# A change to a kernel

A Trainium2 kernel in raw Bass. Each change is traced through the code before it is run; then its result is given, and at the end why.

## The inputs

From the reference program:

~~~python
kernel_name = 'mk_adj_resnorm_d4_adj_r2_b09a2d'
~~~

The reference program's inputs, by name, type and shape:

~~~text
x: float32 [1354, 128]
adj: float32 [1354, 1354]
L0_gnn_Wq: float32 [1024, 128]
L0_gnn_Wk: float32 [1024, 128]
L0_gnn_Wv: float32 [1024, 128]
L0_gnn_Wo: float32 [128, 1024]
L1_gnn_W: float32 [128, 128]
L1_gnn_b: float32 [128]
L2_gnn_kernel: float32 [128, 128]
L2_gnn_bias: float32 [128]
L3_gnn_v_node_feats: float32 [4096, 128]
L3_gnn_uv_W1: float32 [128, 128]
L3_gnn_uv_b1: float32 [128]
L3_gnn_uv_W2: float32 [128, 128]
L3_gnn_uv_b2: float32 [128]
L3_gnn_uv_W3: float32 [128, 128]
L3_gnn_uv_b3: float32 [128]
L3_gnn_vu_W1: float32 [128, 128]
L3_gnn_vu_b1: float32 [128]
L3_gnn_vu_W2: float32 [128, 128]
L3_gnn_vu_b2: float32 [128]
L3_gnn_vu_W3: float32 [128, 128]
L3_gnn_vu_b3: float32 [128]
~~~

## The kernel

This version passes the check below. Parts that the changes do not touch are left out, as marked.

~~~python
from contextlib import ExitStack
import concourse.bass as bass
from concourse import mybir
F32 = mybir.dt.float32
BF16 = mybir.dt.bfloat16
ALU = mybir.AluOpType
ACT = mybir.ActivationFunctionType
AX = mybir.AxisListType
N = 1354
D = 128
H = 8
P = 128
T = -(-N // P)
NPAD = T * P
KROWS = -(-N // T)
NKEYS = [KROWS if t < N - T * (KROWS - 1) else KROWS - 1 for t in range(T)]
RP = [min(P, N - P * i) for i in range(T)]
G = N * D
SCALE = float(D) ** -0.5
EPS = 1e-5
HG = 4
NG = D // HG
CW = [452, 452, 450]
C0 = [0, 452, 904]
MW = 452
M0 = [0, 451, 902]
# ... lines 27 to 33 stand in the diff
MAXROWS = ZROWS + PARTS
ALLROWS = MAXROWS + PARTS
V1 = H + 1
RING = 6
# ... lines 38 to 57 stand in the diff
PROPS = [("x", (0,), "silu"), ("out", (0,), "silu"), ("x", (1,), "relu"),
         ("x", UV, "leaky"), ("out", VU, "leaky"), ("out", UV, "leaky"), ("out", VU, "leaky"), ("out", UV, "leaky")]
# ... lines 60 to 62 left out
def build(nc, x, adj, wqkv, wo, weights, biases, out):
    ctx = ExitStack()
    with ctx:
        def sem(name):
            return ctx.enter_context(nc.semaphore(name))
        def sb(name, shape, dt):
# ... lines 69 to 87 stand in the diff
        avg = sb("avg", [P, P], F32)
        EBSZ = MULS * 452
        QSZ, KSZ = 2 * HG * NPAD // 2, 2 * HG * N // 2
        RSZ = RING * HG * 452
        arena = sb("arena", [P, EBSZ + QSZ + KSZ + RSZ], F32)
        EB0, Q0, K0, R0 = 0, EBSZ, EBSZ + QSZ, EBSZ + QSZ + KSZ
        def carve(at, shape, rows=P, dt=F32):
            size = 1
            for n in shape:
                size *= n
            words = size if dt == F32 else size // 2
            v = arena[0:rows, at:at + words]
            if dt != F32:
                v = v.bitcast(dt)
            if len(shape) == 1:
                return v
            names = "abcd"[: len(shape)]
            return v.rearrange(f"p ({' '.join(names)}) -> p {' '.join(names)}",
                               **{k: n for k, n in zip(names, shape)})
        ebias = carve(EB0, [MULS, 452])
        q_sb = carve(Q0, [2, HG, NPAD], P, BF16)
        k_sb = carve(K0, [2, HG, N], P, BF16)
        ring = carve(R0, [RING, HG, 452])
        x_nat = carve(EB0, [T, D])
# ... lines 112 to 122 stand in the diff
        rsum = [carve(at + P * i, [P]) for i in range(2)]; at += 2 * P
        z_sb = carve(at, [N]); at += N
        mid = [carve(at + N * i, [N]) for i in range(2)]; at += 2 * N
        leak = carve(at, [N]); at += N
        out_sb = carve(at, [NPAD]); at += NPAD
# ... lines 128 to 138 stand in the diff
        wt_ready = sem("wt_ready")
        wt_read = sem("wt_read")
# ... lines 141 to 152 left out
        brow_step = sem("brow_step")
        brow_copied = sem("brow_copied")
        bb_ready = sem("bb_ready")
        eb_sum = sem("eb_sum")
        eb_ready = sem("eb_ready")
# ... lines 158 to 164 stand in the diff
        split_step = sem("split_step")
        st_ready = sem("st_ready")
        exps_done = sem("exps_done")
        adds_done = sem("adds_done")
        sbexp_done = sem("sbexp_done")
        mults_done = sem("mults_done")
# ... lines 171 to 176 stand in the diff
        ot_ready = sem("ot_ready")
        ot_read = sem("ot_read")
# ... lines 179 to 195 left out
        block = ctx.enter_context(nc.Block())
        N_ADJ = 3
# ... lines 198 to 215 stand in the diff
                sp.dma_start(adj_nat[i % 2][0:RP[i], 0:N], adj[P * i:P * i + RP[i], :]).then_inc(adj_loaded[i % 2], 16)
            for i in range(2):
                load_adj(i)
            for i in range(T):
                r = RP[i]
# ... lines 221 to 232 left out
            def load_qk(g, par):
                for b in range(PARTS):
                    sp.dma_start(q_sb[24 * b:24 * b + 24, par, :, 0:N],
                                 qk_parts[0].rearrange("k h g -> (k h) g")[:, bass.ds(g * (HG * N), HG * N)]
                                 .rearrange("r (a n) -> r a n", a=HG)).then_inc(qk_loaded[par], 16)
                    for a in range(PARTS):
                        sp.dma_start(k_sb[24 * b + 8 * a:24 * b + 8 * a + 8, par, :, :].rearrange("r a n -> r (a n)"),
                                     qk_parts[1, b, :, bass.ds(g * (HG * N), HG * N)]).then_inc(qk_loaded[par], 16)
            def load_v(g, par):
                src = v_rows[bass.ds(g * (HG * N * V1), HG * N * V1)].rearrange("(a m) -> a m", a=HG)
                full = (KROWS - 1) * T * V1
# ... lines 244 to 253 stand in the diff
                    sp.dma_start(att[:, bass.ds(g * (HG * N) + (a * N + C0[c]), CW[c])],
                                 o_sb[32 * a:32 * a + V1, q % 2, 0:CW[c]]).then_inc(o_stored[q % 2], 16)
            sp.wait_ge(fill, 4)
# ... lines 257 to 259 left out
            load_v(1, 1)
            for i in range(2, T):
# ... lines 262 to 281 stand in the diff
                store(g, NC * par + 2, 2, it * (2 * NC) + (NC * par + 3))
                if more_qk:
                    sp.wait_ge(pv_done, it * (2 * STEPS) + STEPS * (par + 1))
                    load_v(g + 2, par)
            with sp.Fori(0, NG // 2 - 1) as it:
                group(it, 0, True, True)
                group(it, 1, True, True)
            group(NG // 2 - 1, 0, False, True)
# ... lines 290 to 300 stand in the diff
            sp.dma_start(out[full:N, :], nat[KROWS - 1:KROWS, 0, :]).then_inc(out_stored, 16)
            sp.wait_ge(out_stored, 32)
        @block.gpsimd
        def _(pool):
            nc.gpsimd.memset(ident[:], 0.0).then_inc(s_ident, 1)
            pool.wait_ge(s_ident, 1)
            nc.gpsimd.affine_select(out=ident[:], in_=ident[:], compare_op=ALU.not_equal, fill=1.0, base=0,
                                    pattern=[[-1, P]], channel_multiplier=1).then_inc(s_ident, 1)
            for e in range(2 * T):
                r = RP[e // 2]
                pool.wait_ge(rem1_ready, e + 1)
                nc.gpsimd.tensor_copy(parts[e % 2][0:r, 1, :], rem[e % 2][0:r, :]).then_inc(part2_ready, 1)
# ... lines 313 to 320 stand in the diff
                for u in range(2 * STEPS):
                    if kind(u) == MUL:
# ... lines 323 to 338 stand in the diff
                    s = 3 * i + w
                    src = ps[0:r, 2 * (s % 4):2 * (s % 4) + 2, :].rearrange("p b n -> p (b n)")
# ... lines 341 to 356 left out
            for i in range(T):
                for b, (t0, nt) in enumerate(TB):
                    n = N_ADJ * i + b
                    act.wait_ge(adjt_ready, n + 1)
                    nc.scalar.activation(adjT[0:KROWS, t0:t0 + nt, P * i:P * i + RP[i]],
                                         ps[0:KROWS, n % 6, :].rearrange("p (t n) -> p t n", n=P)[:, 0:nt, 0:RP[i]],
                                         ACT.Copy).then_inc(adjt_read, 1)
            for m in range(MULS):
                act.wait_ge(eb_sum, m + 1)
                s = [s for s in range(STEPS) if kind(s) == MUL][m]
                e = ebias[0:NKEYS[s % T], m, 0:CW[s // T]]
# ... lines 368 to 389 stand in the diff
                act.wait_ge(o_stored[q % 2], it * (64 * NC) + (64 * (q // 2) + 16))
                nc.scalar.activation(o_sb[0:96 + V1, q % 2, 0:CW[q % NC]], ps[0:96 + V1, PV_BANK, 0:CW[q % NC]],
                                     ACT.Copy).then_inc(o_copied, 1)
# ... lines 393 to 396 left out
            def body(it, last):
                for xx in range(2 * STEPS):
# ... lines 399 to 401 left out
                    if u < 2 * STEPS or not last:
                        exps(it, u)
                    if u - 1 < 2 * STEPS or not last:
                        sbexps(it, u - 1)
# ... lines 406 to 411 stand in the diff
                    act.wait_ge(ot_ready, n + 1)
                    nc.scalar.activation(oT[:, 4 * b:4 * b + 4, P * i:P * i + RP[i]],
                                         ps[:, n % 6, :].rearrange("p (h n) -> p h n", n=P)[:, :, 0:RP[i]],
                                         ACT.Copy).then_inc(ot_read, 1)
            def norm(k):
                def std(c):
                    act.wait_ge(var_ready, NC * k + c + 1)
                    nc.scalar.activation(sq[:, C0[c]:C0[c] + CW[c]], ps[:, 7, 0:CW[c]], ACT.Sqrt, bias=epst[:]).then_inc(std_ready, 1)
# ... lines 420 to 455 left out
        def _(dve):
            def third(e):
                r = RP[e // 2]
                dve.wait_ge(part2_ready, e + 1)
                nc.vector.tensor_tensor(parts[e % 2][0:r, 2, :], rem[e % 2][0:r, :], parts[e % 2][0:r, 1, :],
                                        ALU.subtract).then_inc(part3_ready, 1)
            nc.vector.memset(v_out[0][:, :, H:V1], 1.0)
# ... lines 463 to 470 stand in the diff
            nc.vector.memset(k_sb[96:128, :, :, :], 1.0).then_inc(fill, 1)
# ... lines 472 to 480 stand in the diff
                dve.wait_ge(proj_read, 3 * i + w + 1)
                nc.vector.tensor_tensor(rem[e % 2][0:r, :], rem[e % 2][0:r, :], parts[e % 2][0:r, 0, :],
                                        ALU.subtract).then_inc(rem1_ready, 1)
# ... lines 484 to 486 left out
            nc.vector.memset(negmax[:], 0.0).then_inc(pv_clear, 1)
            dve.wait_ge(pv_clear, 1)
            for i in range(T):
                dve.wait_ge(adj_loaded[i % 2], 16 * (i // 2 + 1))
# ... lines 491 to 504 stand in the diff
                c, t = divmod(s, T)
                dve.wait_ge(bb_ready, c + 1)
                nc.vector.scalar_tensor_tensor(out=ebias[0:NKEYS[t], m, 0:CW[c]], in0=adjT[0:NKEYS[t], t, C0[c]:C0[c] + CW[c]],
# ... lines 508 to 574 stand in the diff
                o = o_nat[i % 3]
                if i >= 2:
                    dve.wait_ge(on_ready, i - 1)
                nc.vector.reciprocal(rsum[i % 2][0:r, :], o[0:r, H, :]).then_inc(rsum_ready, 1)
                dve.wait_ge(rsum_ready, i + 1)
                nc.vector.tensor_tensor(o[0:r, 0:H, :], o[0:r, 0:H, :], rsum[i % 2][0:r, :].unsqueeze(1).to_broadcast([r, H, P]),
                                        ALU.mult).then_inc(on_ready, 1)
            def norm(k, layer_chunk):
# ... lines 583 to 588 left out
                for c in range(NC):
                    cs = slice(C0[c], C0[c] + CW[c])
                    y = layer_chunk(c)
                    nc.vector.tensor_tensor(z_sb[:, cs], y, xT[:, cs], ALU.add).then_inc(z_ready, 1)
                for c in range(NC):
                    cs = slice(C0[c], C0[c] + CW[c])
                    dve.wait_ge(mean_ready, NC * k + c + 1)
                    nc.vector.tensor_tensor(cen[:, cs], z_sb[:, cs], ps[:, 5 + c % 2, 0:CW[c]], ALU.subtract).then_inc(cen_ready, 1)
                for c in range(NC):
                    close(c)
            def projected(c):
# ... lines 600 to 606 stand in the diff
            for k, (src, layers, fn) in enumerate(PROPS):
                for st, c in wave(len(layers)):
# ... lines 609 to 611 left out
                    if fn == "leaky":
                        cs = slice(C0[c], C0[c] + CW[c])
                        dst = out_sb if st == len(layers) else mid[st - 1]
                        dve.wait_ge(act_done, dense)
                        nc.vector.scalar_tensor_tensor(out=dst[:, cs], in0=leak[:, cs], scalar=0.01, in1=leak[:, cs],
                                                       op0=ALU.mult, op1=ALU.max).then_inc(leaky_done, 1)
                        lk += 1
                if k in NORM_AFTER:
# ... lines 620 to 622 left out
                    norm(NORM_AFTER[k], lambda c: out_sb[:, C0[c]:C0[c] + CW[c]])
# ... lines 624 to 661 stand in the diff
                    if n >= 6:
                        pe.wait_ge(adjt_read, n - 5)
                    for t in range(t0, t0 + nt):
                        last = nc.tensor.transpose(ps[0:KROWS, n % 6, P * (t - t0):P * (t - t0) + RP[i]], cols[:, t, :],
                                                   ident[0:RP[i], 0:RP[i]])
                    last.then_inc(adjt_ready, 1)
            pe.wait_ge(bmax_ready, T)
            nc.tensor.transpose(ps[:, 6, 0:P], negmax[:], ident[:]).then_inc(brow_ready, 1)
            pe.wait_ge(brow_copied, 16 * PARTS * (1 + 2 * HG))
            pe.wait_ge(adjt_read, N_ADJ * T)
# ... lines 672 to 719 stand in the diff
                    pe.wait_ge(v_loaded[par], it * 32 + 32)
                if t == 0:
                    pe.wait_ge(o_copied, it * (2 * NC) + (u // T + 1))
# ... lines 723 to 761 stand in the diff
                        pe.wait_ge(ot_read, n - 5)
                    for h in range(4):
                        last = nc.tensor.transpose(ps[:, n % 6, P * h:P * h + RP[i]], o_nat[i % 3][0:RP[i], 4 * b + h, :],
# ... lines 765 to 770 stand in the diff
                    last = nc.tensor.matmul(dst, woT[:, h, :], oT[:, h, C0[c]:C0[c] + CW[c]], start=(h == 0), stop=(h == H - 1))
                last.then_inc(y_ready, 1)
# ... lines 773 to 786 left out
            def naturals(k, src):
                cols = src[:, 0:T * KROWS].rearrange("p (m t) -> p t m", t=T)
                for b, (t0, nt) in enumerate(TB):
                    for t in range(t0, t0 + nt):
                        last = nc.tensor.transpose(ps[0:KROWS, 5 + b, P * (t - t0):P * (t - t0) + D], cols[:, t, :], ident[:])
# ... lines 792 to 796 left out
            for k, (src, layers, fn) in enumerate(PROPS):
# ... lines 798 to 804 left out
                for st, c in wave(len(layers)):
                    cs = slice(C0[c], C0[c] + CW[c])
                    if st == 0:
                        if k and c == 0:
                            pe.wait_ge(agg_read, NC * k)
                        for t in range(T):
                            if c == 0 and t in (0, 4, 8):
                                pe.wait_ge(nat_read, NC * k + t // 4 + 1)
                            last = nc.tensor.matmul(ps[:, c, 0:CW[c]], nat[0:KROWS, t, :], adjT[0:KROWS, t, cs],
# ... lines 814 to 833 left out
    before = sum(NC * len(layers) for _, layers, _ in PROPS[:k])
# ... lines 835 to 846 left out
_WEIGHTS = ["L1_gnn_W", "L2_gnn_kernel"] + [f"L3_gnn_{d}_W{i}" for d in ("uv", "vu") for i in (1, 2, 3)]
_BIASES = ["L1_gnn_b", "L2_gnn_bias"] + [f"L3_gnn_{d}_b{i}" for d in ("uv", "vu") for i in (1, 2, 3)]
def kernel(**inputs):
# ... lines 850 to 854 left out
    def arg(name):
        a = np.ascontiguousarray(inputs[name])
        arrays["in_" + name] = a
        return nc.dram_tensor("in_" + name, a.shape, mybir.dt.from_np(a.dtype), kind="ExternalInput").ap()
    x, adj = arg("x"), arg("adj")
    wqkv = [arg("L0_gnn_W" + n) for n in "qkv"]
    wo = arg("L0_gnn_Wo")
    weights = [arg(n) for n in _WEIGHTS]
    biases = [arg(n) for n in _BIASES]
# ... lines 864 to 867 left out
~~~

## The check

Each version is built for the chip and then run in the instruction-level simulator with its race detector on. The run must end, and the outputs must be finite and agree with the reference within bounds. A version can fail by a data race, a semaphore race, a deadlock, NaN or inf, wrong values, a read of memory that it has not written, or a refusal by the build. The simulator fills memory that was never written with NaN and refuses most reads of bytes that still belong to an earlier tile. The race detector takes semaphore waits and drains, with what follows from them, as order. Queue order serves between TensorE's matmuls and transposes, except in the row-tile case below; on another engine it does not order a compute instruction's write after an earlier compute instruction's read, whatever the distance. It also counts as data races, when nothing orders them, two engines on one PSUM bank and 32-partition quadrant, reads included; two matmuls from different row tiles of one tiling mode into one bank and quadrant; and two Pool instructions in which different Q7 cores both read or both write the same 16 partitions, the cores being counted from each operand's start partition. A wait on an engine's compute instruction covers its earlier compute instructions. Most reads of SBUF or PSUM bytes last written under another tensor's name are refused, padding included.

## Change 1, to the kernel above

~~~diff
--- before.py
+++ after.py
@@ -27,7 +27,8 @@
 NC = len(CW)
 STEPS = NC * T
 PAIRS = HG * T * NC // 2
-SLOTS = PAIRS + 1
+BATCHES = [(0, 4), (4, 4), (8, T - 8)]
+SLOTS = PAIRS + len(BATCHES)
 PARTS = 3
 SROWS = PARTS * PARTS * H
 ZROWS = 96
@@ -38,20 +39,55 @@
 LAG = 4
 ACT_LEAD = RING
 DVE_LEAD = RING
-S_FIRST, S_LAST = 2, 30
-ADD, MUL = "a", "m"
-KIND = "".join(ADD if s in (0, 1, 4, 7, 10, 13, 16, 19, 22, 26, 31, 32) else MUL for s in range(STEPS))
-PAIRS_AT = [0] * STEPS
-for _s in range(S_FIRST, S_LAST + 1):
-    _n = S_LAST + 1 - S_FIRST
-    PAIRS_AT[_s] = (_s + 1 - S_FIRST) * PAIRS // _n - (_s - S_FIRST) * PAIRS // _n
-PAIR_FROM = [sum(PAIRS_AT[:s]) for s in range(STEPS)]
+AHEAD = 17
+ADD, MUL, PE = "a", "m", "p"
+KIND = "mammamammammammamammammammamammam"
+assert len(KIND) == STEPS
+A_PAIRS, P_PAIRS = 0, 4
+STEP_PAIRS = {ADD: A_PAIRS, PE: P_PAIRS}
+_fixed = sum(STEP_PAIRS.get(x, 0) for x in KIND)
+_rest = PAIRS - _fixed
+_muls = KIND.count(MUL)
+PAIRS_IN = []
+for _s, _k in enumerate(KIND):
+    _m = KIND[:_s].count(MUL)
+    PAIRS_IN.append(STEP_PAIRS[_k] if _k != MUL else (_m + 1) * _rest // _muls - _m * _rest // _muls)
+PASS_PAIRS = [PAIRS_IN[(w - AHEAD) % STEPS] for w in range(STEPS)]
+PAIR_FROM = [sum(PASS_PAIRS[:w]) for w in range(STEPS + 1)]
+BATCH_END = [next(w for w in range(STEPS + 1) if 2 * PAIR_FROM[w] >= (i + n) * HG * NC) for i, n in BATCHES]
 ADDS = KIND.count(ADD)
+EXPS = STEPS - ADDS
 MULS = KIND.count(MUL)
+PLANS = {ADD: ["0123V", "01P23V", "0P12P3V"], MUL: ["0123V", "01P23V", "0P12P3V", "0P1P2P3V", "0P1P2P3PV"],
+         PE: ["0123V", "01P23V", "0P12P3V", "0P1P2P3V", "0P1P2P3PV"]}
+def slot_of(z):
+    g, w = divmod(z, STEPS)
+    return 0 if z == 0 else SLOTS * g + PAIR_FROM[w] + sum(w > e for e in [0] + BATCH_END[:-1]) - 1
+def batch_before(z):
+    g, w = divmod(z, STEPS)
+    if z and w == 0:
+        return len(BATCHES) * g - 1
+    return len(BATCHES) * g + BATCH_END.index(w) if w in BATCH_END else None
+def plan(u, maxing):
+    p = 9
+    items = []
+    for x in PLANS[kind(u)][PAIRS_IN[u % STEPS]]:
+        if x != "P":
+            items.append(x)
+        elif maxing:
+            p += 1
+            items.append(p)
+    return items
 def adds_before(u):
     return u // STEPS * ADDS + KIND[: u % STEPS].count(ADD)
 def muls_before(u):
     return u // STEPS * MULS + KIND[: u % STEPS].count(MUL)
+def exps_before(u):
+    return u // STEPS * (STEPS - ADDS) + (u % STEPS - KIND[: u % STEPS].count(ADD))
+def slot(u):
+    return u % (2 * STEPS) % RING
+def last_user(u):
+    return next(v for v in range(u - 1, u - 2 * RING - 1, -1) if slot(v) == slot(u))
 def kind(u):
     return KIND[u % STEPS]
 UV, VU = (2, 3, 4), (5, 6, 7)
@@ -69,19 +105,17 @@
             return ctx.enter_context(nc.sbuf_tensor(name, shape, dt))
         qk_parts = nc.dram_tensor("qk_parts", [2, PARTS, H, G], BF16, kind="Internal").ap()
         v_rows = nc.dram_tensor("v_rows", [G * V1], F32, kind="Internal").ap()
+        x_cols = nc.dram_tensor("x_cols", [D, N], F32, kind="Internal").ap()
         att = nc.dram_tensor("att", [V1, G], F32, kind="Internal").ap()
         adjT = sb("adjT", [P, T, N], F32)
-        xT = sb("xT", [P, NPAD], F32)
-        woT = sb("woT", [P, H, D], F32)
-        wts = sb("wts", [P, 8, D], F32)
-        bia = sb("bia", [P, 8], F32)
         ident = sb("ident", [P, P], F32)
+        ident2 = sb("ident2", [P, P], F32)
         v_sb = sb("v_sb", [P, 2, HG, T * V1], F32)
-        o_sb = sb("o_sb", [P, 2, 512], F32)
+        o_sb = sb("o_sb", [P, 2, 452], F32)
         maxes = sb("maxes", [P, 2 * PAIRS], F32)
         negmax = sb("negmax", [P, P], F32)
-        rowrem = sb("rowrem", [HG * T, P], F32)
-        rowparts = sb("rowparts", [HG * T, PARTS, P], BF16)
+        rowrem = sb("rowrem", [16, P], F32)
+        rowparts = sb("rowparts", [16, len(BATCHES), PARTS, P], BF16)
         biasrow = sb("biasrow", [PARTS, NPAD], BF16)
         ones3 = sb("ones3", [PARTS, KROWS], BF16)
         epst = sb("epst", [P, 1], F32)
@@ -112,11 +146,12 @@
         wT = carve(EB0 + T * D, [3, 1024])
         rem = [carve(EB0 + T * D + 3072 + 1024 * i, [1024]) for i in range(2)]
         assert T * D + 3072 + 2048 <= EBSZ
-        w_nat = carve(R0, [4, H, D])
-        parts = [carve(R0 + 4096 + 1536 * i, [PARTS, 1024], P, BF16) for i in range(2)]
-        v_out = [carve(R0 + 4096 + 3072, [P, V1]), carve(EB0 + T * D + 5120, [P, V1])]
+        w_nat = carve(R0, [3, H, D])
+        parts = [carve(R0 + 3072 + 1536 * i, [PARTS, 1024], P, BF16) for i in range(2)]
+        v_out = [carve(R0 + 6144, [P, V1]), carve(EB0 + T * D + 5120, [P, V1])]
+        xT0 = carve(R0 + 6144 + P * V1, [NPAD])
         adj_nat = [carve(R0 + NPAD * i, [NPAD]) for i in range(2)]
-        assert 4096 + 3072 + P * V1 <= RSZ and T * D + 5120 + P * V1 <= EBSZ and 2 * NPAD <= 4096
+        assert 6144 + P * V1 + NPAD <= RSZ and T * D + 5120 + P * V1 <= EBSZ and 2 * NPAD <= 3072
         at = 0
         oT = carve(0, [H, N]); at += H * N
         o_nat = [carve(at + V1 * P * i, [V1, P]) for i in range(3)]; at += 3 * V1 * P
@@ -128,11 +163,16 @@
         cen = carve(at, [N]); at += N
         sq = carve(at, [N]); at += N
         nat = carve(at, [T, D]); at += T * D
+        xT = carve(at, [NPAD]); at += NPAD
+        wo_nat = carve(at, [D * H]); at += D * H
+        woT = carve(at, [H, D]); at += H * D
+        wts = carve(at, [8, D]); at += 8 * D
+        bia = carve(at, [8]); at += 8
         assert at <= EBSZ + QSZ + KSZ + RSZ
         ps = ctx.enter_context(nc.psum_tensor("ps", [P, 8, 512], F32))
         ST_BANK, PV_BANK = 4, 7
         s_ident = sem("s_ident")
-        w_loaded = sem("w_loaded")
+        w_loaded = [sem(f"w_loaded{i}") for i in range(3)]
         x_loaded = sem("x_loaded")
         small_loaded = sem("small_loaded")
         fill = sem("fill")
@@ -158,7 +198,7 @@
         pv_clear = sem("pv_clear")
         qk_loaded = [sem(f"qk_loaded{i}") for i in range(2)]
         v_loaded = [sem(f"v_loaded{i}") for i in range(2)]
-        maxrow_loaded = [sem(f"maxrow_loaded{i}") for i in range(2)]
+        maxrow_loaded = [sem(f"maxrow_loaded{i}") for i in range(len(BATCHES))]
         s_ready = sem("s_ready")
         s_read = sem("s_read")
         negmax_ready = sem("negmax_ready")
@@ -171,6 +211,11 @@
         pv_done = sem("pv_done")
         o_copied = sem("o_copied")
         o_stored = [sem(f"o_stored{i}") for i in range(2)]
+        xt_stored = sem("xt_stored")
+        xt_loaded = sem("xt_loaded")
+        wo_loaded = sem("wo_loaded")
+        wot_ready = sem("wot_ready")
+        wot_read = sem("wot_read")
         on_loaded = [sem(f"on_loaded{i}") for i in range(3)]
         rsum_ready = sem("rsum_ready")
         on_ready = sem("on_ready")
@@ -198,18 +243,16 @@
         TB = [(0, 4), (4, 4), (8, T - 8)]
         @block.sync
         def _(sp):
-            sp.dma_start(w_nat[:, 0, :, :], wqkv[0].rearrange("(j h) c -> j h c", h=H)).then_inc(w_loaded, 16)
+            sp.dma_start(w_nat[:, 0, :, :], wqkv[0].rearrange("(j h) c -> j h c", h=H)).then_inc(w_loaded[0], 16)
             sp.dma_start(x_nat[:, 0:T - 1, :], x[0:(T - 1) * P, :].rearrange("(i p) d -> p i d", p=P)).then_inc(x_loaded, 16)
             sp.dma_start(x_nat[0:RP[-1], T - 1, :], x[(T - 1) * P:N, :]).then_inc(x_loaded, 16)
             for w in (1, 2):
-                sp.dma_start(w_nat[:, w, :, :], wqkv[w].rearrange("(j h) c -> j h c", h=H)).then_inc(w_loaded, 16)
-            sp.dma_start(w_nat[:, 3, :, :].rearrange("p h d -> p (h d)"), wo).then_inc(w_loaded, 16)
-            for n in range(8):
-                sp.dma_start(wts[:, n, :], weights[n]).then_inc(small_loaded, 16)
-                sp.dma_start(bia[:, n:n + 1], biases[n].rearrange("(d o) -> d o", o=1)).then_inc(small_loaded, 16)
+                sp.dma_start(w_nat[:, w, :, :], wqkv[w].rearrange("(j h) c -> j h c", h=H)).then_inc(w_loaded[w], 16)
             def load_adj(i):
                 if i == 0:
-                    sp.wait_ge(wt_ready, 11)
+                    sp.wait_ge(wt_ready, 9)
+                    sp.wait_ge(wt_read, 9)
+                    sp.dma_start(x_cols, xT0[:, 0:N]).then_inc(xt_stored, 16)
                 if i >= 2:
                     sp.wait_ge(adjt_ready, N_ADJ * (i - 1))
                     sp.wait_ge(bmax_ready, i - 1)
@@ -244,10 +287,15 @@
                 sp.dma_start(v_sb[0:KROWS - 1, par, :, :],
                              src[:, 0:full].rearrange("a (p x) -> p a x", x=T * V1)).then_inc(v_loaded[par], 16)
                 sp.dma_start(v_sb[KROWS - 1:KROWS, par, :, 0:V1], src[:, full:full + V1].rearrange("(o a) x -> o a x", o=1)).then_inc(v_loaded[par], 16)
-            def maxrows(par):
+            def maxrows(it, beta):
+                gbase, b = divmod(beta, len(BATCHES))
+                i0, n = BATCHES[b]
+                sp.wait_ge(split_step, it * (6 * len(BATCHES)) + (3 * beta + 3))
                 for k in range(PARTS):
-                    sp.dma_start(q_sb[ZROWS + k:ZROWS + k + 1, par, :, :].rearrange("o a (i j) -> o (a i) j", j=P),
-                                 rowparts[:, k, :]).then_inc(maxrow_loaded[par], 16)
+                    for a in range(HG):
+                        row = q_sb[ZROWS + k:ZROWS + k + 1, gbase % 2, a, P * i0:P * (i0 + n)]
+                        sp.dma_start(row.rearrange("o (i j) -> o i j", j=P),
+                                     rowparts[a * n:(a + 1) * n, b, k, :]).then_inc(maxrow_loaded[b], 16)
             def store(g, q, c, cnt):
                 sp.wait_ge(o_copied, cnt + 1)
                 for a in range(HG):
@@ -262,20 +310,19 @@
                 load_adj(i)
             sp.wait_ge(brow_step, 4)
             for k in range(PARTS):
-                sp.dma_start(biasrow[k:k + 1, :].rearrange("o (i j) -> o i j", j=P), rowparts[0:T, k, :]).then_inc(brow_copied, 16)
+                sp.dma_start(biasrow[k:k + 1, :].rearrange("o (i j) -> o i j", j=P), rowparts[0:T, 0, k, :]).then_inc(brow_copied, 16)
                 for par in range(2):
                     for a in range(HG):
                         sp.dma_start(q_sb[MAXROWS + k:MAXROWS + k + 1, par, a, :].rearrange("o (i j) -> o i j", j=P),
-                                     rowparts[0:T, k, :]).then_inc(brow_copied, 16)
-            sp.wait_ge(split_step, 3)
-            maxrows(0)
+                                     rowparts[0:T, 0, k, :]).then_inc(brow_copied, 16)
+            maxrows(0, 0)
             def group(it, par, more_qk, more_max):
                 g = it * 2 + par
                 for c in range(NC - 1):
+                    maxrows(it, 3 * par + c + 1)
                     store(g, NC * par + c, c, it * (2 * NC) + (NC * par + c + 1))
                 if more_max:
-                    sp.wait_ge(split_step, it * 6 + (3 * par + 6))
-                    maxrows(1 - par)
+                    maxrows(it, 3 * par + 3)
                 if more_qk:
                     sp.wait_ge(st_ready, it * (2 * HG * STEPS) + HG * STEPS * (par + 1))
                     load_qk(g + 2, par)
@@ -290,11 +337,17 @@
             group(NG // 2 - 1, 1, False, False)
             for i in range(2):
                 sp.wait_ge(o_stored[i], 64 * (NG // 2) * NC + 16)
+            sp.wait_ge(xt_stored, 16)
+            sp.dma_start(wo_nat, wo).then_inc(wo_loaded, 16)
             for i in range(T):
                 if i >= 3:
                     sp.wait_ge(ot_ready, 2 * (i - 2))
                 sp.dma_start(o_nat[i % 3][0:RP[i], :, :],
                              att[:, P * P * i:P * P * i + P * RP[i]].rearrange("h (r j) -> r h j", j=P)).then_inc(on_loaded[i % 3], 16)
+            sp.dma_start(xT[:, 0:N], x_cols).then_inc(xt_loaded, 16)
+            for n in range(8):
+                sp.dma_start(wts[:, n, :], weights[n]).then_inc(small_loaded, 16)
+                sp.dma_start(bia[:, n:n + 1], biases[n].rearrange("(d o) -> d o", o=1)).then_inc(small_loaded, 16)
             sp.wait_ge(nat_read, NC * (len(PROPS) + 1))
             full = (KROWS - 1) * T
             sp.dma_start(out[0:full, :].rearrange("(p t) d -> p t d", t=T), nat[0:KROWS - 1, :, :]).then_inc(out_stored, 16)
@@ -313,8 +366,8 @@
             pool.wait_ge(eb_ready, MULS)
             def mults(it, u):
                 c, t = divmod(u % STEPS, T)
-                pool.wait_ge(exps_done, it * (2 * HG * MULS) + HG * (muls_before(u) + 1))
-                w = ring[0:NKEYS[t], u % RING, :, 0:CW[c]]
+                pool.wait_ge(exps_done, it * (2 * HG * EXPS) + HG * (exps_before(u) + 1))
+                w = ring[0:NKEYS[t], slot(u), :, 0:CW[c]]
                 e = ebias[0:NKEYS[t], muls_before(u % STEPS), 0:CW[c]].unsqueeze(1).to_broadcast([NKEYS[t], HG, CW[c]])
                 nc.gpsimd.tensor_tensor(w, w, e, ALU.mult).then_inc(mults_done, 1)
             with pool.Fori(0, NG // 2) as it:
@@ -323,16 +376,15 @@
                         mults(it, u)
         @block.scalar
         def _(act):
-            for b in range(11):
+            for b in range(9):
                 act.wait_ge(wt_ready, b + 1)
-                if b < 8:
-                    dst = wT[:, b // 2, 512 * (b % 2):512 * (b % 2) + 512] if b < 6 else \
-                        woT[:, 4 * (b - 6):4 * (b - 6) + 4, :].rearrange("p h d -> p (h d)")
+                if b < 3:
+                    a = 512 * b
+                    w = min(512, N - a)
+                    nc.scalar.activation(xT0[:, a:a + w], ps[:, b % 8, 0:w], ACT.Copy).then_inc(wt_read, 1)
+                else:
+                    dst = wT[:, (b - 3) // 2, 512 * ((b - 3) % 2):512 * ((b - 3) % 2) + 512]
                     nc.scalar.activation(dst, ps[:, b % 8, :], ACT.Copy).then_inc(wt_read, 1)
-                else:
-                    a = 512 * (b - 8)
-                    w = min(512, N - a)
-                    nc.scalar.activation(xT[:, a:a + w], ps[:, b % 8, 0:w], ACT.Copy).then_inc(wt_read, 1)
             for i in range(T):
                 r = RP[i]
                 for w in range(3):
@@ -368,22 +420,21 @@
                 nc.scalar.activation(e, e, ACT.Exp).then_inc(eb_ready, 1)
             def exps(it, u):
                 c, t = divmod(u % STEPS, T)
-                slot = u % RING
                 if kind(u) == ADD:
                     return
-                if u >= RING or not isinstance(it, int) or it > 0:
-                    act.wait_ge(pv_done, it * (2 * STEPS) + (u - RING + 1))
+                if last_user(u) >= 0 or not isinstance(it, int) or it > 0:
+                    act.wait_ge(pv_done, it * (2 * STEPS) + (last_user(u) + 1))
                 for a in range(HG):
                     j = HG * u + a
                     act.wait_ge(st_ready, it * (2 * HG * STEPS) + (j + 1))
-                    nc.scalar.activation(ring[0:NKEYS[t], slot, a, 0:CW[c]], ps[0:NKEYS[t], ST_BANK + j % 3, 0:CW[c]],
+                    nc.scalar.activation(ring[0:NKEYS[t], slot(u), a, 0:CW[c]], ps[0:NKEYS[t], ST_BANK + j % 3, 0:CW[c]],
                                          ACT.Exp).then_inc(exps_done, 1)
             def sbexps(it, u):
                 if kind(u) != ADD:
                     return
                 c, t = divmod(u % STEPS, T)
                 act.wait_ge(adds_done, it * (2 * HG * ADDS) + HG * (adds_before(u) + 1))
-                w = ring[0:NKEYS[t], u % RING, :, 0:CW[c]]
+                w = ring[0:NKEYS[t], slot(u), :, 0:CW[c]]
                 nc.scalar.activation(w, w, ACT.Exp).then_inc(sbexp_done, 1)
             def copy_sums(it, q):
                 act.wait_ge(pv_done, it * (2 * STEPS) + T * (q + 1))
@@ -406,6 +457,10 @@
             with act.Fori(0, NG // 2 - 1) as it:
                 body(it, False)
             body(NG // 2 - 1, True)
+            for b in range(2):
+                act.wait_ge(wot_ready, b + 1)
+                nc.scalar.activation(woT[:, 4 * b:4 * b + 4, :].rearrange("p h d -> p (h d)"), ps[:, 6 + b, :],
+                                     ACT.Copy).then_inc(wot_read, 1)
             for i in range(T):
                 for b in range(2):
                     n = 2 * i + b
@@ -463,8 +518,7 @@
             nc.vector.memset(v_out[1][:, :, H:V1], 1.0)
             nc.vector.memset(avg[:], 1.0 / D)
             nc.vector.memset(epst[:], EPS)
-            nc.vector.memset(ones3[:], 1.0)
-            nc.vector.memset(xT[:, N:NPAD], 0.0).then_inc(fill, 1)
+            nc.vector.memset(ones3[:], 1.0).then_inc(fill, 1)
             nc.vector.memset(q_sb[0:64, :, :, N:NPAD], 0.0)
             nc.vector.memset(q_sb[64:96, :, :, :], 0.0).then_inc(fill, 1)
             nc.vector.memset(k_sb[64:96, :, :, :], 0.0)
@@ -472,9 +526,13 @@
             nc.vector.memset(v_sb[:], 0.0).then_inc(fill, 1)
             for i in range(2):
                 nc.vector.memset(o_sb[:, i, :], 0.0).then_inc(o_stored[i], 16)
-            dve.wait_ge(wt_ready, 11)
+            for b in range(len(BATCHES)):
+                nc.vector.memset(rowparts[:, b, :, :], 0.0).then_inc(maxrow_loaded[b], 16)
+            dve.wait_ge(wt_ready, 9)
             for i in range(2):
                 nc.vector.memset(adj_nat[i][:, N:NPAD], 0.0).then_inc(fill, 1)
+            dve.wait_ge(s_ident, 2)
+            nc.vector.tensor_scalar(ident2[:], ident[:], 2.0, None, ALU.mult).then_inc(fill, 1)
             for e in range(2 * T):
                 i, w = divmod(e, 2)
                 r = RP[i]
@@ -491,14 +549,14 @@
                 nc.vector.tensor_reduce(negmax[0:RP[i], i:i + 1], adj_nat[i % 2][0:RP[i], 0:N], op=ALU.max,
                                         axis=AX.X, negate=True).then_inc(bmax_ready, 1)
             dve.wait_ge(brow_ready, 1)
-            nc.vector.tensor_scalar(rowparts[0:T, 0, :], ps[0:T, 6, 0:P], 2.0, None, ALU.mult).then_inc(brow_step, 1)
+            nc.vector.tensor_scalar(rowparts[0:T, 0, 0, :], ps[0:T, 6, 0:P], 2.0, None, ALU.mult).then_inc(brow_step, 1)
             dve.wait_ge(brow_step, 1)
-            nc.vector.scalar_tensor_tensor(out=rowrem[0:T, :], in0=ps[0:T, 6, 0:P], scalar=2.0, in1=rowparts[0:T, 0, :],
+            nc.vector.scalar_tensor_tensor(out=rowrem[0:T, :], in0=ps[0:T, 6, 0:P], scalar=2.0, in1=rowparts[0:T, 0, 0, :],
                                            op0=ALU.mult, op1=ALU.subtract).then_inc(brow_step, 1)
             dve.wait_ge(brow_step, 2)
-            nc.vector.tensor_copy(rowparts[0:T, 1, :], rowrem[0:T, :]).then_inc(brow_step, 1)
+            nc.vector.tensor_copy(rowparts[0:T, 0, 1, :], rowrem[0:T, :]).then_inc(brow_step, 1)
             dve.wait_ge(brow_step, 3)
-            nc.vector.tensor_tensor(rowparts[0:T, 2, :], rowrem[0:T, :], rowparts[0:T, 1, :], ALU.subtract).then_inc(brow_step, 1)
+            nc.vector.tensor_tensor(rowparts[0:T, 0, 2, :], rowrem[0:T, :], rowparts[0:T, 0, 1, :], ALU.subtract).then_inc(brow_step, 1)
             dve.wait_ge(v_stored[1], 16 * len(range(1, T, 2)))
             dve.wait_ge(adjt_read, N_ADJ * T)
             for m, s in enumerate(s for s in range(STEPS) if kind(s) == MUL):
@@ -508,67 +566,68 @@
                                                scalar=2.0, in1=ps[0:NKEYS[t], c, 0:CW[c]], op0=ALU.mult,
                                                op1=ALU.add).then_inc(eb_sum, 1)
             nc.vector.memset(ps[:, PV_BANK, :], 0.0).then_inc(o_copied, 1)
-            def max_pair(it, gbase, p):
-                sl = SLOTS * gbase + p
-                b = 2 * (sl % 2)
+            def max_pair(it, z, p):
+                sl = slot_of(z) + p
+                col = 2 * (PAIR_FROM[z % STEPS] + p)
                 dve.wait_ge(s_ready, it * (2 * SLOTS) + (sl + 1))
-                nc.vector.tensor_reduce(maxes[:, 2 * p:2 * p + 2], ps[:, b:b + 2, 0:MW], op=ALU.max,
+                nc.vector.tensor_reduce(maxes[:, col:col + 2], ps[:, 2 * (sl % 2):2 * (sl % 2) + 2, 0:MW], op=ALU.max,
                                         axis=AX.X).then_inc(s_read, 1)
-            def group_max(it, gbase):
-                dve.wait_ge(s_read, it * (2 * SLOTS) + (SLOTS * gbase + PAIRS))
-                nc.vector.tensor_reduce(negmax[:, 0:HG * T], maxes[:].rearrange("p (x c) -> p x c", c=NC), op=ALU.max, axis=AX.X,
-                                        negate=True).then_inc(negmax_ready, 1)
-            def split_max(it, gbase, first=False):
-                sl = SLOTS * gbase + PAIRS
-                src = ps[0:HG * T, 2 * (sl % 2), 0:P]
+            def batch_max(it, z):
+                beta = batch_before(z + 1)
+                if beta is None:
+                    return
+                i0, n = BATCHES[beta % 3]
+                dve.wait_ge(s_read, it * (2 * SLOTS) + (slot_of(z) + PASS_PAIRS[z % STEPS]))
+                nc.vector.tensor_reduce(negmax[:, 0:HG * n].rearrange("p (a i) -> p i a", i=n),
+                                        maxes[:, HG * NC * i0:HG * NC * (i0 + n)].rearrange("p (i a c) -> p i a c", a=HG, c=NC),
+                                        op=ALU.max, axis=AX.X, negate=True).then_inc(negmax_ready, 1)
+            def split_max(it, z, sl):
+                beta = batch_before(z)
+                gbase, b = divmod(beta, len(BATCHES))
+                n = HG * BATCHES[b][1]
+                src = ps[0:n, 2 * (sl % 2), 0:P]
                 dve.wait_ge(s_ready, it * (2 * SLOTS) + (sl + 1))
-                if first:
+                if isinstance(it, int) and it == 0 and beta == 0:
                     dve.wait_ge(brow_copied, 16 * PARTS * (1 + 2 * HG))
-                else:
-                    dve.wait_ge(maxrow_loaded[(gbase - 1) % 2], it * 48 + 48 * ((gbase - 1) // 2 + 1))
-                nc.vector.tensor_copy(rowparts[:, 0, :], src).then_inc(split_step, 1)
-                dve.wait_ge(split_step, it * 6 + (3 * gbase + 1))
-                nc.vector.tensor_tensor(rowrem[:], src, rowparts[:, 0, :], ALU.subtract).then_inc(s_read, 1)
+                dve.wait_ge(maxrow_loaded[b], it * 384 + (192 * gbase + 16))
+                nc.vector.tensor_copy(rowparts[0:n, b, 0, :], src).then_inc(split_step, 1)
+                dve.wait_ge(split_step, it * (6 * len(BATCHES)) + (3 * beta + 1))
+                nc.vector.tensor_tensor(rowrem[0:n, :], src, rowparts[0:n, b, 0, :], ALU.subtract).then_inc(s_read, 1)
                 dve.wait_ge(s_read, it * (2 * SLOTS) + (sl + 1))
-                nc.vector.tensor_copy(rowparts[:, 1, :], rowrem[:]).then_inc(split_step, 1)
-                dve.wait_ge(split_step, it * 6 + (3 * gbase + 2))
-                nc.vector.tensor_tensor(rowparts[:, 2, :], rowrem[:], rowparts[:, 1, :], ALU.subtract).then_inc(split_step, 1)
-            for p in range(PAIRS):
-                max_pair(0, 0, p)
-            group_max(0, 0)
-            split_max(0, 0, True)
+                nc.vector.tensor_copy(rowparts[0:n, b, 1, :], rowrem[0:n, :]).then_inc(split_step, 1)
+                dve.wait_ge(split_step, it * (6 * len(BATCHES)) + (3 * beta + 2))
+                nc.vector.tensor_tensor(rowparts[0:n, b, 2, :], rowrem[0:n, :], rowparts[0:n, b, 1, :],
+                                        ALU.subtract).then_inc(split_step, 1)
             def add_bias(it, u, a):
                 c, t = divmod(u % STEPS, T)
-                if a == 0 and (u >= RING or not isinstance(it, int) or it > 0):
-                    dve.wait_ge(pv_done, it * (2 * STEPS) + (u - RING + 1))
+                if a == 0 and (last_user(u) >= 0 or not isinstance(it, int) or it > 0):
+                    dve.wait_ge(pv_done, it * (2 * STEPS) + (last_user(u) + 1))
                 j = HG * u + a
                 dve.wait_ge(st_ready, it * (2 * HG * STEPS) + (j + 1))
                 nc.vector.scalar_tensor_tensor(
-                    out=ring[0:NKEYS[t], u % RING, a, 0:CW[c]], in0=adjT[0:NKEYS[t], t, C0[c]:C0[c] + CW[c]],
+                    out=ring[0:NKEYS[t], slot(u), a, 0:CW[c]], in0=adjT[0:NKEYS[t], t, C0[c]:C0[c] + CW[c]],
                     scalar=2.0, in1=ps[0:NKEYS[t], ST_BANK + j % 3, 0:CW[c]], op0=ALU.mult,
                     op1=ALU.add).then_inc(adds_done, 1)
-            def step(it, u, maxing):
-                s = u % STEPS
-                nxt = u // STEPS + 1
-                pairs = list(range(PAIR_FROM[s], PAIR_FROM[s] + PAIRS_AT[s])) if maxing else []
-                for a in range(HG):
-                    if a % 2 == 0 and pairs:
-                        max_pair(it, nxt, pairs.pop(0))
-                    if kind(u) == ADD:
-                        add_bias(it, u, a)
-                for p in pairs:
-                    max_pair(it, nxt, p)
-                if maxing and s == S_LAST:
-                    group_max(it, nxt)
-                if maxing and s == S_LAST + 1:
-                    split_max(it, nxt)
+            def step(it, u, maxing, scoring=True):
+                z = u + AHEAD
+                for x in plan(u, maxing) if scoring else [p + 10 for p in range(PASS_PAIRS[z % STEPS])]:
+                    if not isinstance(x, str):
+                        max_pair(it, z, x - 10)
+                    elif x != "V" and kind(u) == ADD:
+                        add_bias(it, u, int(x))
+                if maxing:
+                    batch_max(it, z)
+                if batch_before(z) is not None and (maxing or z == 2 * STEPS):
+                    split_max(it, z, slot_of(z) + (PASS_PAIRS[z % STEPS] if maxing else 0))
+            for u in range(-AHEAD, 0):
+                step(0, u, True, False)
             for u in range(DVE_LEAD):
                 step(0, u, True)
             with dve.Fori(0, NG // 2 - 1) as it:
                 for xx in range(2 * STEPS):
                     step(it, xx + DVE_LEAD, True)
             for u in range(DVE_LEAD, 2 * STEPS):
-                step(NG // 2 - 1, u, u < STEPS)
+                step(NG // 2 - 1, u, u + AHEAD < 2 * STEPS)
             for i in range(T):
                 r = RP[i]
                 dve.wait_ge(on_loaded[i % 3], 16 * (i // 3 + 1))
@@ -600,7 +659,9 @@
                 dve.wait_ge(y_ready, c + 1)
                 return ps[:, 6 + c % 2, 0:CW[c]] if c < 2 else ps[:, 0, 0:CW[c]]
             dve.wait_ge(y_ready, 1)
+            dve.wait_ge(xt_loaded, 16)
             nc.vector.memset(out_sb[:, N:NPAD], 0.0)
+            nc.vector.memset(xT[:, N:NPAD], 0.0)
             norm(0, projected)
             dense = 0
             lk = 0
@@ -624,38 +685,38 @@
         @block.tensor
         def _(pe):
             pe.wait_ge(s_ident, 2)
-            pe.wait_ge(w_loaded, 64)
-            pe.wait_ge(x_loaded, 32)
-            for b in range(11):
+            for b in range(9):
+                if b == 0:
+                    pe.wait_ge(x_loaded, 32)
+                elif b % 2 == 1 and b >= 3:
+                    pe.wait_ge(w_loaded[(b - 3) // 2], 16)
                 if b >= 8:
                     pe.wait_ge(wt_read, b - 7)
                 for q in range(4):
-                    if b < 6:
-                        src = w_nat[:, b // 2, 4 * (b % 2) + q, :]
-                    elif b < 8:
-                        src = w_nat[:, 3, :, :].rearrange("p h d -> p (h d)").rearrange("p (j h) -> p h j", h=H)[:, 4 * (b - 6) + q, :]
-                    elif 4 * (b - 8) + q < T:
-                        src = x_nat[0:RP[4 * (b - 8) + q], 4 * (b - 8) + q, :]
+                    if b >= 3:
+                        src = w_nat[:, (b - 3) // 2, 4 * ((b - 3) % 2) + q, :]
+                    elif 4 * b + q < T:
+                        src = x_nat[0:RP[4 * b + q], 4 * b + q, :]
                     else:
                         continue
                     r = src.shape[0]
                     last = nc.tensor.transpose(ps[:, b % 8, P * q:P * q + r], src, ident[0:r, 0:r])
                 last.then_inc(wt_ready, 1)
-            pe.wait_ge(wt_read, 11)
+            pe.wait_ge(wt_read, 9)
             for i in range(T):
                 for w in range(3):
                     s = 3 * i + w
                     if s >= 4:
                         pe.wait_ge(proj_read, s - 3)
                     for h in range(2):
-                        last = nc.tensor.matmul(ps[0:RP[i], 2 * (s % 4) + h, :], xT[:, P * i:P * i + RP[i]],
+                        last = nc.tensor.matmul(ps[0:RP[i], 2 * (s % 4) + h, :], xT0[:, P * i:P * i + RP[i]],
                                                 wT[:, w, 512 * h:512 * h + 512], start=True, stop=True)
                     last.then_inc(proj_ready, 1)
             pe.wait_ge(proj_read, 3 * T)
             for i in range(T):
                 pe.wait_ge(adj_loaded[i % 2], 16 * (i // 2 + 1))
                 if i == 0:
-                    pe.wait_ge(fill, 6)
+                    pe.wait_ge(fill, 7)
                 cols = adj_nat[i % 2][0:RP[i], 0:T * KROWS].rearrange("p (m t) -> p t m", t=T)
                 for b, (t0, nt) in enumerate(TB):
                     n = N_ADJ * i + b
@@ -672,48 +733,54 @@
             for c in range(NC):
                 nc.tensor.matmul(ps[0:KROWS, c, 0:CW[c]], ones3[:], biasrow[:, C0[c]:C0[c] + CW[c]], start=True,
                                  stop=True).then_inc(bb_ready, 1)
-            def score_pair(it, gbase, p):
+            def score_pair(it, z, p):
+                gbase, w = divmod(z, STEPS)
                 par = gbase % 2
-                sl = SLOTS * gbase + p
+                sl = slot_of(z) + p
                 if not (isinstance(it, int) and it == 0 and sl < 2):
                     pe.wait_ge(s_read, it * (2 * SLOTS) + (sl - 1))
-                if p == 0:
+                if PAIR_FROM[w] + p == 0:
                     pe.wait_ge(qk_loaded[par], it * 192 + 192 * (gbase // 2 + 1))
                 for e in range(2):
-                    a, rest = divmod(2 * p + e, T * NC)
-                    i, c = divmod(rest, NC)
+                    i, rest = divmod(2 * (PAIR_FROM[w] + p) + e, HG * NC)
+                    a, c = divmod(rest, NC)
                     last = nc.tensor.matmul(ps[:, 2 * (sl % 2) + e, 0:MW], q_sb[0:ZROWS, par, a, P * i:P * i + P],
                                             k_sb[0:ZROWS, par, a, M0[c]:M0[c] + MW], start=True, stop=True)
                 last.then_inc(s_ready, 1)
-            def turn_max(it, gbase):
-                sl = SLOTS * gbase + PAIRS
+            def turn_max(it, z, sl):
                 pe.wait_ge(s_read, it * (2 * SLOTS) + (sl - 1))
-                pe.wait_ge(negmax_ready, it * 2 + (gbase + 1))
+                pe.wait_ge(negmax_ready, it * (2 * len(BATCHES)) + (batch_before(z) + 1))
                 nc.tensor.transpose(ps[:, 2 * (sl % 2), 0:P], negmax[:], ident[:]).then_inc(s_ready, 1)
             def scores(it, u, a):
                 s = u % STEPS
                 par = u // STEPS % 2
                 c, t = divmod(s, T)
                 rows = MAXROWS if kind(u) == MUL else ALLROWS
-                if s == 0 and a == 0:
-                    pe.wait_ge(maxrow_loaded[par], it * 48 + 48 * (u // (2 * STEPS) + 1))
+                if t == 0 and a == 0:
+                    pe.wait_ge(maxrow_loaded[c], it * 384 + (192 * (u // STEPS + 1) + 16))
                 j = HG * u + a
                 jb = j - 3
                 if jb >= 0 or not isinstance(it, int) or it > 0:
                     ub = jb // HG
-                    if kind(ub) == MUL:
-                        pe.wait_ge(exps_done, it * (2 * HG * MULS) + (HG * muls_before(ub) + jb % HG + 1))
+                    if kind(ub) != ADD:
+                        pe.wait_ge(exps_done, it * (2 * HG * EXPS) + (HG * exps_before(ub) + jb % HG + 1))
                     else:
                         pe.wait_ge(adds_done, it * (2 * HG * ADDS) + (HG * adds_before(ub) + jb % HG + 1))
-                nc.tensor.matmul(ps[0:NKEYS[t], ST_BANK + j % 3, 0:CW[c]],
-                                 k_sb[0:rows, par, a, t:t + T * (NKEYS[t] - 1) + 1:T],
-                                 q_sb[0:rows, par, a, C0[c]:C0[c] + CW[c]], start=True, stop=True).then_inc(st_ready, 1)
+                bank = ps[0:NKEYS[t], ST_BANK + j % 3, 0:CW[c]]
+                last = nc.tensor.matmul(bank, k_sb[0:rows, par, a, t:t + T * (NKEYS[t] - 1) + 1:T],
+                                        q_sb[0:rows, par, a, C0[c]:C0[c] + CW[c]], start=True, stop=kind(u) != PE)
+                if kind(u) == PE:
+                    last = nc.tensor.matmul(bank, ident2[0:NKEYS[t], 0:NKEYS[t]], adjT[0:NKEYS[t], t, C0[c]:C0[c] + CW[c]],
+                                            start=False, stop=True)
+                last.then_inc(st_ready, 1)
             def values(it, u):
                 s = u % STEPS
                 par = u // STEPS % 2
                 c, t = divmod(s, T)
                 if kind(u) == MUL:
                     pe.wait_ge(mults_done, it * (2 * MULS) + (muls_before(u) + 1))
+                elif kind(u) == PE:
+                    pe.wait_ge(exps_done, it * (2 * HG * EXPS) + HG * (exps_before(u) + 1))
                 else:
                     pe.wait_ge(sbexp_done, it * (2 * ADDS) + (adds_before(u) + 1))
                 if s == 0:
@@ -723,39 +790,40 @@
                 r = NKEYS[t]
                 for a in range(HG):
                     last = nc.tensor.matmul(ps[32 * a:32 * a + V1, PV_BANK, 0:CW[c]], v_sb[0:r, par, a, V1 * t:V1 * t + V1],
-                                            ring[0:r, u % RING, a, 0:CW[c]], start=(t == 0), stop=(t == T - 1))
+                                            ring[0:r, slot(u), a, 0:CW[c]], start=(t == 0), stop=(t == T - 1))
                 last.then_inc(pv_done, 1)
             def step(it, u, maxing, scoring, with_values):
-                s = u % STEPS
-                nxt = u // STEPS + 1
-                pairs = list(range(PAIR_FROM[s], PAIR_FROM[s] + PAIRS_AT[s])) if maxing else []
-                for a in range(HG):
-                    if a % 2 == 0 and pairs:
-                        score_pair(it, nxt, pairs.pop(0))
-                    if scoring:
-                        scores(it, u, a)
-                if with_values:
-                    values(it, u - LAG)
-                for p in pairs:
-                    score_pair(it, nxt, p)
-                if maxing and s == S_LAST + 1:
-                    turn_max(it, nxt)
+                z = u + AHEAD
+                for x in plan(u, maxing):
+                    if not isinstance(x, str):
+                        score_pair(it, z, x - 10)
+                    elif x == "V":
+                        if with_values:
+                            values(it, u - LAG)
+                    elif scoring:
+                        scores(it, u, int(x))
+                if batch_before(z) is not None and (maxing or z == 2 * STEPS):
+                    turn_max(it, z, slot_of(z) + (PASS_PAIRS[z % STEPS] if maxing else 0))
             pe.wait_ge(eb_sum, MULS)
             pe.wait_ge(brow_step, 2)
-            for p in range(PAIRS):
-                score_pair(0, 0, p)
-            turn_max(0, 0)
+            for u in range(-AHEAD, 0):
+                step(0, u, True, False, False)
             for u in range(LAG):
                 step(0, u, True, True, False)
             with pe.Fori(0, NG // 2 - 1) as it:
                 for xx in range(2 * STEPS):
                     step(it, xx + LAG, True, True, True)
             for u in range(LAG, 2 * STEPS + LAG):
-                step(NG // 2 - 1, u, u < STEPS, u < 2 * STEPS, True)
+                step(NG // 2 - 1, u, u + AHEAD < 2 * STEPS, u < 2 * STEPS, True)
+            pe.wait_ge(wo_loaded, 16)
+            pe.wait_ge(o_copied, NC * NG + 1)
+            for b in range(2):
+                for h in range(4):
+                    last = nc.tensor.transpose(ps[:, 6 + b, P * h:P * h + P],
+                                               wo_nat.rearrange("p (j h) -> p h j", h=H)[:, 4 * b + h, :], ident[:])
+                last.then_inc(wot_ready, 1)
             for i in range(T):
                 pe.wait_ge(on_ready, i + 1)
-                if i == 0:
-                    pe.wait_ge(o_copied, NC * NG + 1)
                 for b in range(2):
                     n = 2 * i + b
                     if n >= 6:
@@ -765,6 +833,7 @@
                                                    ident[0:RP[i], 0:RP[i]])
                     last.then_inc(ot_ready, 1)
             pe.wait_ge(ot_read, 2 * T)
+            pe.wait_ge(wot_read, 2)
             for c in range(NC):
                 dst = ps[:, 6 + c % 2, 0:CW[c]] if c < 2 else ps[:, 0, 0:CW[c]]
                 for h in range(H):
~~~

### Trace

1. The hunks in order.
- Constants: `SLOTS`, `BATCHES`, `KIND`, `PASS_PAIRS`, slot helpers.
- SBUF: `xT`, `woT`, `wts` and `bia` leave their own tensors; `x_cols` (DRAM) and `ident2` arrive; `rowparts` gains a batch axis.
- Arena: `w_nat` drops to 3 weights, `parts` and `v_out[0]` move, `xT0` is carved from the ring region; the late phase gets `xT`, `wo_nat`, `woT`, `wts`, `bia`.
- Semaphores: `w_loaded` becomes a list and the list `maxrow_loaded` grows to `len(BATCHES)`; `xt_stored`, `xt_loaded`, `wo_loaded`, `wot_ready`, `wot_read` are new.
- SP: stores `xT0` to `x_cols`, sends row maxima in batches, loads `wo`, `xT`, weights late.
- Pool and ACT: `slot(u)`, `EXPS`, 9 startup copies, `woT` copies.
- DVE: fills, batched maxima and splits, plan-driven steps.
- PE: 9 startup rounds of transposes, batched score pairs and turns, optional bias matmul, late `woT` transposes.

2. Constants. N=1354 gives T=11, KROWS=124, STEPS=33, PAIRS=66, BATCHES (0,4),(4,4),(8,3), SLOTS=69. `KIND` has no "p", so the `ident2` matmul branch is never emitted. Its length is asserted against 33.

3. Does the arena hold the new late tensors? Words: oT 10832, o_nat to 14288, rsum to 14544, z to 15898, mid to 18606, leak to 19960, out_sb to 21368, cen to 22722, sq to 24076, nat to 25484, xT to 26892, wo_nat to 27916, woT to 28940, wts to 29964, bia to 29972. The arena is MULS*452 + 5632 + 5416 + 10848, so 31388 at 21 MULs and 30936 at 20. It fits. In the ring region 6144+1152+1408 = 8704 is below 10848. Outside the arena SBUF shrinks by more than 13000 bytes and grows by about 2050.

4. Startup counts. PE makes three rounds of x transposes and then six rounds of weight transposes. b=3, 5 and 7 wait `w_loaded[0..2]` at 16; b=8 waits `wt_read` 1 for bank 0. ACT makes 9 copies. `fill` is raised for ones3, q_sb, k_sb, v_sb, two adjacency pads and ident2: 7, as `pe.wait_ge(fill, 7)` asks. SP's `fill` wait of 4 is met with v_sb, so the shift by one is consistent.

5. Could adjacency loads overwrite live `w_nat`? `adj_nat` spans R0..R0+2816. Both `load_adj(0)` and the DVE pad memset wait `wt_ready` 9, after the last weight transpose. Closed.

6. Batched maxima. Batch 0 needs 48 maxima (24 pairs), batch 1 another 24 pairs, batch 2 the last 18. Columns C0[0]: 0..452 need row blocks 0..3; 452..904 need up to 7; 904..1354 need up to 10. `scores` waits `maxrow_loaded[c]` at t=0, a=0, so each chunk waits for its batch, and earlier batches were waited before. Counts: a 16 from the memset, then 12 DMAs of 16 = 192 per group; for group 0 the wait is 208, for group 1 it is 400, per trip +384. All agree.

7. Is `rowparts` rewritten while a DMA reads it? `split_max` waits `maxrow_loaded[b]` at 192*gbase+16, which is every store of the previous group. Batch 0 of group 0 also waits all `brow_copied`. Closed. `negmax` is rewritten only after `split_max` waited for the transpose's `s_ready`; `maxes` columns are rewritten only after a score pair that PE issued behind `negmax_ready`.

8. Does SP's order block? `maxrows(it, 3*par+c+1)` precedes `store(c)`. With AHEAD=17 the batch turns fall around u=-5, 7 and 16 of a group, while store 0 needs u of 10 plus LAG. SP therefore gets each batch before the data it would hold up; no cycle shows.

9. Ring slots: 66 % 6 = 0, so `last_user(u)` is u-6 and `pv_done` counts agree with the former ones.

10. `xT0`. It occupies R0+7296..R0+8704. A ring slot is 4*452 = 1808 words, so slot 4 is R0+7232..R0+9040 and covers all of `xT0`. Its readers are the projection matmuls and `sp.dma_start(x_cols, xT0[:, 0:N]).then_inc(xt_stored, 16)`, which starts after `wt_read` 9. What orders slot 4's first write after both? The matmuls are covered: `proj_ready` leads through to later steps on PE.

11. For the DMA, the semaphore raised at completion is `xt_stored`. The sole wait on it is `sp.wait_ge(xt_stored, 16)` after the last group's stores; the semaphore is new, so no untouched line can name it. Step u=4 of group 0 writes `ring[..., slot(4), ...]`, by ACT's `Exp` or DVE's `add_bias`. For u=4 in group 0 `last_user` is negative, so no `pv_done` wait; only `st_ready` is waited. Behind `st_ready` stand `maxrow_loaded`, `qk_loaded`, `brow_copied` and `adj_loaded`, none raised by this DMA.

12. Could a later SP DMA's completion cover it? The Trainium skill's DMA page says completion is not FIFO per issuing engine, that nothing orders DMAs across the 16 engines, and that the order to rely on is the completion semaphore. The change itself splits `w_loaded` into three for separate waits, which fits DMAs counted as unordered. So the DMA's read of `xT0` and the write of ring slot 4 are unordered. By contrast `v_out[1]`, also stored by DMA, has an explicit `v_stored[1]` wait before its bytes are reused.

13. Remaining places. `xT` is loaded after `xt_stored` and DVE waits `xt_loaded`. `woT` uses banks 6 and 7 after `o_copied` NC*NG+1 and behind earlier PE waits. `wo_nat` is written after all stores of `o_sb`, whose last values follow the last ring reads. The waits on `small_loaded` are in lines left out.

14. Weighing: layout, counts and batch protocol close. The one open access is the `x_cols` store reading ring slot 4's bytes with no wait on `xt_stored` before the first ring writes there. In time the DMA would end long before, so values would likely be right, but the race detector needs an order that the code lacks. The forecast is a data race between that DMA's read and the step-4 write.

Verdict before the run: it fails with a data race (chance of passing: 24 in 100).

### Result

The version failed with a data race.

~~~text
RaceCondition: Single-core race (core 0)
WRITE(negmax) without proper synchronization with prior op READ(negmax) which is PE instruction #473, but this WRITE is only synchronized with PE instructions through #468.
Prior Instruction I-5951 :  PE Matmult wait:S[negmax_ready]>=R[PE_tmp_5948] out=[dt.float32@ps_set:[[4096, 128], [1, 128]]] in=[dt.float32@ident_set:[[128, 128], [1, 128]], dt.float32@negmax_set:[[128, 128], [1, 128]]] start_tensor_calc=True stop_tensor_calc=True is_transpose=True tile_size=(128, 128) tile_position=(0, 0)  update:S[s_ready]++1
Current Instruction I-3423 : DVE TensorReduce wait:S[s_read]>=R[DVE_tmp_3397] out=[dt.float32@negmax_set:[[128, 128], [1, 3], [3, 4]]] in=[dt.float32@maxes_set+96:[[132, 128], [3, 12], [1, 3]]] op=AluOpType.max axis=AxisListType.X negate=True  update:S[negmax_ready]++1
~~~

## Trying a fix

The current instruction is DVE's `batch_max` for batch 2 (`maxes_set+96`, three columns). The prior one, PE #473, is `turn_max`'s transpose. `KIND[15]` is "a", so `PASS_PAIRS[32]` is 0. `PAIR_FROM[32]` is already 66, and the new `BATCH_END` line gives [12, 25, 32]. `batch_before` then names batch 2 at w=32 and again at the next w=0. DVE writes `negmax` at z=31 and z=32, before the split at z=32. Its add for u=15 covers PE through #468; four value matmuls and the transpose follow, making #473. `slot_of` and `SLOTS` allow one turn, at w=0. The last end must therefore be `STEPS`. Mending the table keeps both engines on that turn; a wait alone would leave the duplicate turn and its counts. Ends 12 and 25 are sound.

~~~diff
--- before.py
+++ after.py
@@ -55,5 +55,5 @@
 PASS_PAIRS = [PAIRS_IN[(w - AHEAD) % STEPS] for w in range(STEPS)]
 PAIR_FROM = [sum(PASS_PAIRS[:w]) for w in range(STEPS + 1)]
-BATCH_END = [next(w for w in range(STEPS + 1) if 2 * PAIR_FROM[w] >= (i + n) * HG * NC) for i, n in BATCHES]
+BATCH_END = [next(w for w in range(STEPS + 1) if 2 * PAIR_FROM[w] >= (i + n) * HG * NC) for i, n in BATCHES[:-1]] + [STEPS]
 ADDS = KIND.count(ADD)
 EXPS = STEPS - ADDS
~~~

Batch 2 is reduced once, at z=32, and turned and split once, at the next w=0, where `slot_of` puts its slot: 68 plus three pairs gives 71, and z=34 starts at 72. The turn falls at u=16, before chunk 2 needs its rows at step 22, and SP takes it after store 0. No space changes. The risk is a later fault in the loop or late arena phase that this early stop hid. Chance of passing: 77 in 100.

The patched version passed the check.

The run confirms that one closing of batch 2 passes, though the patched version was not run on a chip. The new end removes the duplicate reduction, turn and split, so it cures the fault and gives up no part of the change; the check names no other place to mend. One reading in the try is wrong: "three columns". The output pattern `[1, 3], [3, 4]` covers 12 columns of `negmax`, three row blocks for four heads.

## Why change 1 failed

The rule that decides the case is one closing per batch. `batch_before` may answer through `BATCH_END` and, separately, through `if z and w == 0`; the last batch satisfies both once its pairs run out before the group does. Before the change, `group_max` and `split_max` ran once per group: for group 0 before the first step, for each later group at `S_LAST` and `S_LAST + 1` of the group before it.

A chip is likely harmed too (not run). The racing rewrite stores the same maxima, but the repeated split adds 3 to `split_step`: it reaches 12 after betas 0, 1, 2, 2, and `maxrows` for beta 3 may send stale rows. The extra turn also puts `s_ready` one ahead of `slot_of`, so a later `max_pair` may read its banks before its score pair has written them.

The trace in hindsight. The forecast of a data race came true, but by a wrong cause. Step 12 decided it with "unordered" for `xT0`; the patched version keeps those lines and passed. Within one ring a later packet's write comes after an earlier packet's read, and the next 128-row adjacency load on that queue likely uses the same 16 engines, so `adj_loaded[0]` at 16 likely covers the store's read. Step 12's "unordered" and step 14's "an order that the code lacks" are then false.

Step 7 is false: "rewritten only after `split_max` waited" fails at z=32, where `batch_max` comes first. Its "Closed", for `rowparts`, is false as well: the second split of batch 2, at z=33, waits on `maxrow_loaded[2]` at the same count as the first, while `maxrows` for beta 2 may still be reading those rows. Step 14's "batch protocol close" is false for the same reason. Step 8's "u=-5, 7 and 16" misses the extra turn at u=15, and the middle turn is at u=8. The last entry of `BATCH_END` was never evaluated.

To carry over. When a schedule table is searched by a cumulative count, evaluate its last entry where trailing steps add nothing, and check that a separate end-of-group case does not fire for the same batch again.
